# A change to a kernel

A Trainium2 kernel in raw Bass. Each change is traced through the code before it is run; then its result is given, and at the end why.

## The inputs

From the reference program:

~~~python
kernel_name = 'mk_recurrent_d1_jaxref_r8_281d79'
~~~

The reference program's inputs, by name, type and shape:

~~~text
L0_attn_x: float32 [16, 256, 128]
L0_attn_Wq: float32 [128, 128]
L0_attn_Aq: float32 [128, 8]
L0_attn_Bq: float32 [8, 128]
L0_attn_Wk: float32 [128, 128]
L0_attn_Ak: float32 [128, 8]
L0_attn_Bk: float32 [8, 128]
L0_attn_Wv: float32 [128, 128]
L0_attn_Av: float32 [128, 8]
L0_attn_Bv: float32 [8, 128]
L0_attn_Wp: float32 [128, 128]
L0_ffn_W1: float32 [8, 128, 512]
L0_ffn_b1: float32 [8, 512]
L0_ffn_W2: float32 [8, 512, 128]
L0_ffn_b2: float32 [8, 128]
L0_ffn_Wr: float32 [128, 8]
L0_ffn_br: float32 [8]
~~~

## The kernel

This version passes the check below. Parts that the changes do not touch are left out, as marked.

~~~python
from contextlib import ExitStack
import numpy as np
import concourse.bass as bass
import concourse.mybir as mybir
F32 = mybir.dt.float32
BF16 = mybir.dt.bfloat16
I32 = mybir.dt.int32
U32 = mybir.dt.uint32
ALU = mybir.AluOpType
ACT = mybir.ActivationFunctionType
AX = mybir.AxisListType
P = 128
NB, T, D = 16, 256, 128
NT = NB * T // P
H, DH = 16, 8
NP = H // 2
BLK = 64
NBLK = T // BLK
RANK = 8
LORA_SCALE = 16 / RANK
E, HID = 8, 512
VL = BLK
NC_H = HID // P
W2, NB1, CROW = HID, HID + NC_H * D, HID + NC_H * D + NC_H
WB = CROW + D
SLOT_TILES = (NB * T + E * (P - 1)) // P
ROW, ROW_TOKEN = D + 16, D
SLOT_ROWS = (SLOT_TILES + 3) // 4 * 4
ROWS_PER_P = SLOT_ROWS
EPS = 1e-5
LN_GROUPS = (slice(0, 4), slice(4, 8), slice(8, NT))
NEG = -1e30
PLACES_BOTH = ((2,), (5,), ())
PLACES_Q = ((0, 1), (3,), (4,))
PLACES_K = ((3, 4), (0,), (1,))
COPIES = [len(both) + len(q) + len(k) for both, q, k in zip(PLACES_BOTH, PLACES_Q, PLACES_K)]
PART_BUFS = 4
ROW_STEP = 8
CONST_SLOT, MAX_SLOT = 6, 7
FIRST_MAX, MAX_STEP = ROW_STEP + MAX_SLOT, 2 * ROW_STEP
MAX_PARTS = 4
HALF = 64
STACKS = 4
XT = ((0, 1), (1, 2)) + tuple((b, b + 2) for b in range(2, NB, 2))
NX = len(XT)
XT_OF = {b: m for m, (b0, b1) in enumerate(XT) for b in range(b0, b1)}
NORM_VEC, NORM_ACT = (0, 1), (2, 4, 5)
NORM_POOL = tuple(n for n in range(NT) if n not in NORM_VEC + NORM_ACT)
UNITS = ([(3, (p, p + 1)) for p in range(0, NP, 2)] + [(2, (p, p + 1)) for p in range(0, NP, 2)]
         + [(1, tuple(range(p, p + 4))) for p in (0, 4)] + [(0, tuple(range(NP)))])
NU = len(UNITS)
GROUPS = ((0, 1), (2, 3), (4, 5), (6, 7), (8, 9), (10,))
NG = len(GROUPS)
BURSTS = ((0, 1, 2, 3), (4, 5, 6, 7), (8, 9, 10))
NPV = len(BURSTS)
BURST_OF = {u: n for n, units in enumerate(BURSTS) for u in units}
BURST_AT = {2: (0, 0), 4: (0, 1), 0: (1, 2)}
PROBS = 8
AHEAD = 4
TURN_O, PROJECT, TURN_MAX, TURN_BACK, VALUES_OF, OUT = 1, 1, 2, 3, 3, 4
FIRST_SCATTER = NG + 2
FIRST_TILE = FIRST_SCATTER + NT + 3
TURNS = list(range(FIRST_TILE, FIRST_TILE + SLOT_TILES))
PLACES = [divmod(g, NG) for g in TURNS + [TURNS[-1] + 1]]
TILES_AT = {place: (t,) for t, place in enumerate(PLACES)}
SCATTER_AT = {divmod(FIRST_SCATTER + n, NG): n for n in range(NT)}
QUADS = (SLOT_TILES + 3) // 4
ROWS_PLACE = divmod(FIRST_TILE - 1, NG)
TURN_AT = {PLACES[max(4 * q - 2, 0)]: q for q in range(1, QUADS)} | {ROWS_PLACE: 0}
ROWS_AT = {PLACES[4 * q - 6]: q for q in range(2, QUADS)}
ZERO_CHUNKS = 5
CLEAR_AT = {(0, 0): 0, (0, 1): 1, (0, 2): 2, (0, 4): 3, (0, 5): 4}
EXPERT_AT = {(1 + e // 2, 4 + e % 2): e for e in range(E)}
K_ON_ACT = 2
CROW_AT = (5, 1)
CROW_SPREAD_AT = (5, 2)
XT_AT = {(0, g): (2 * g + 3, 2 * g + 4) for g in range((NX - 3) // 2)}
LOGITS_AT = {(0, g + 1): ms for (_, g), ms in XT_AT.items()}
CHOOSE_AT, COUNT_AT, RANK_AT = (0, 4), (0, 5), (1, 0)
CHUNK = 4
CHUNKS = NT // CHUNK
FIRST_LOAD = TURNS[-1] + 3
LOAD_AT = {divmod(FIRST_LOAD + c, NG): c for c in range(CHUNKS)}
GATE_AT = {divmod(FIRST_LOAD + 2 + c, NG): c for c in range(CHUNKS)}
PRODUCT_AT = {divmod(i * NG + g + 1, NG): c for (i, g), c in GATE_AT.items()}
GATED_AT = {max(divmod(i * NG + g + 1, NG), (2 * c + 3, 0)): c for (i, g), c in PRODUCT_AT.items() if c < CHUNKS - 1}
POOL_ADDS = 4
STORE_AT = {divmod(i * NG + g + 2, NG): c for (i, g), c in GATED_AT.items()}
def bank_uses():
    vec, act = [], []
# ... lines 91 to 104 left out
    for i in range(NB):
        for g, units in enumerate(GROUPS):
# ... lines 107 to 125 left out
                act.append(("counts",))
            if (i, g) == RANK_AT:
                vec.append(("rank",))
            if (i, g) == CROW_AT:
                vec.append(("crow",))
            if (i, g) == CROW_SPREAD_AT:
                vec += [("crow", 0), ("crow", 1)]
# ... lines 133 to 142 left out
VEC, ACTS = bank_uses()
def program(nc, x, w_dense, lora, br, b1, w_experts, const_f32, const_bf16, const_rows, zero_rows, out):
    x_tiles = x.rearrange("b (j p) d -> p (b j) d", p=P)
    out_tiles = out.rearrange("b (j p) d -> p (b j) d", p=P)
    xs_dram = nc.dram_tensor("sorted_rows", [SLOT_ROWS * P, ROW], F32).ap()
    y_dram = nc.dram_tensor("expert_rows", [(NT + SLOT_ROWS) * P, D], F32).ap()
    y_tiles = y_dram[0:NT * P].rearrange("(n p) d -> p n d", p=P)
    const_bf16, const_rows, zero_rows = (a.bitcast(BF16) for a in (const_bf16, const_rows, zero_rows))
    ctx = ExitStack()
    with ctx:
        def sb(name, shape, dt=F32):
            return ctx.enter_context(nc.sbuf_tensor(name, shape, dt))
        def sem(name):
            return ctx.enter_context(nc.semaphore(name))
        banks = [ctx.enter_context(nc.psum_tensor(f"bank{i}", [P, 512], F32)) for i in range(8)]
        vec_bank, act_bank, pv_bank = banks[0:4], banks[4:7], banks[7]
        cf = sb("cf", [P, 2 * P + 64 + NT + ROWS_PER_P])
        ident_f = cf[:, 0:P]
        ones_f = cf[:, P:2 * P]
        iota8 = cf[:, 2 * P:2 * P + 8]
        iota_tile = cf[0:1, 2 * P + 8:2 * P + 8 + SLOT_TILES]
        of_half = cf[:, 2 * P + 50:2 * P + 52]
        token_ids = cf[:, 2 * P + 64:2 * P + 64 + NT]
        spare_ids = cf[:, 2 * P + 64 + NT:]
        cb = sb("cb", [P, 2 * BLK + 2 * P + 2 * (NT + 1) * E + 2], BF16)
        mask_qk = cb[:, 0:BLK]
        mask_kq = cb[:, BLK:2 * BLK]
# ... lines 170 to 185 left out
        b1_cols = sb("b1_cols", [P, E, NC_H, E])
        zeros = sb("zeros", [P, D])
        x_all = sb("x_all", [P, NT, D])
        rows_all = sb("rows_all", [P, NT, ROW])
        xn_all = rows_all[:, :, 0:D]
        xnT_all = sb("xnT_all", [P, NB, T])
        s_all = xnT_all[:, :, :].rearrange("p b (j d) -> p (b j) d", d=D)
        stats = sb("stats", [P, NT, 6])
# ... lines 194 to 197 left out
        logits = sb("logits", [P, NT, E])
        onehot_b = sb("onehot_b", [P, NT, E], BF16)
        tile_counts = sb("tile_counts", [P, 2, P], BF16)
        r32 = sb("r32", [P, 4, NT])
        r8 = sb("r8", [P, 8, E])
        r8i = sb("r8i", [P, 2, E], I32)
        slot_of = sb("slot_of", [P, NT], U32)
        te_cmp = sb("te_cmp", [1, SLOT_TILES, E])
        te_f = sb("te_f", [1, 2, SLOT_TILES])
        tile_expert = sb("tile_expert", [1, SLOT_TILES], I32)
# ... lines 208 to 221 left out
        w_all = sb("w_all", [P, E, WB])
        w_slots = sb("w_slots", [P, 3, WB])
        w_slot = [w_slots[:, r] for r in range(3)]
        xs_slot = sb("xs_slot", [P, 2, 4, ROW])
        token_of = sb("token_of", [P, SLOT_ROWS], U32)
        xsT_slot = sb("xsT_slot", [P, 2, 4, P])
        crow_diag = hT[0:E, :, :, :].rearrange("p r c k -> p (r c k)").rearrange("p (e d) -> p e d", e=E)
        clear_src = w_all[:, :, :].rearrange("p e f -> p (e f)")[:, 0:ROWS_PER_P * ROW].rearrange("p (r d) -> p r d", d=ROW)
        rt = xs_slot[:, :, :, :].rearrange("p r j d -> p (r j d)")[:, 0:3 * NT * E].rearrange("p (c n) -> p c n", c=3)
        y_slot = sb("y_slot", [P, 3, D])
        y_tok = xn_all
        gate_e = [w_slot[r][:, 0:CHUNK * D].rearrange("p (j d) -> p j d", d=D) for r in range(2)]
        names = """x_in0 x_in1 x_in2 x_in3 x_in4 dense_in ident_in masks_in biases_in zero_src zero_rows_src zeros_out lora_ps w_eff_done experts_in
            var_done std_done nmr_done dve_seq xn_vec xn_pool xn_act lg_done part1_done part2_done part3_done
            q1_out0 q1_out1 q1_out2 q1_out3 q2_out0 q2_out1 q2_out2 q2_out3 q3_out0 q3_out1 q3_out2 q3_out3 nmax_zero max_zeroed0 max_zeroed1
            const_rows_in vd_zero vd_one onehot_done counts_done slots_done tile_expert_done scattered row_pads ids_done spare_src tokens_kept
            max_in0 max_in1 nmax1 nmax_r nmax2 nmax3
            v_half_done pv_ps oT_done rz_done b1_done b1_cols_done crow_diag_done
            w_done xs_in0 xs_in1 y_out0 y_out1 y_out2
            gathered0 gathered1 gathered2 gathered3 gathered4 gathered5 gathered6 gathered7 tanh_done gate_done gated_done
            added added_vec last_done stored""".split()
        S = {n: sem(n) for n in names}
        vec_full, vec_empty = ([sem(f"vec_{n}{k}") for k in range(4)] for n in ("full", "empty"))
        act_full, act_empty = ([sem(f"act_{n}{k}") for k in range(3)] for n in ("full", "empty"))
        def wait(eng, name, value):
            if value > 0:
                eng.wait_ge(S[name], value)
# ... lines 249 to 251 left out
        def wait_vec_full(eng, *key):
            k, use = VEC[key]
            eng.wait_ge(vec_full[k], use + 1)
            return vec_bank[k], vec_empty[k]
        def wait_act_full(eng, *key):
            k, use = ACTS[key]
            eng.wait_ge(act_full[k], use + 1)
            return act_bank[k], act_empty[k]
        def wait_vec_emptied(eng, *key):
            k, use = VEC[key]
            eng.wait_ge(vec_empty[k], use + 1)
        def wait_act_emptied(eng, *key):
            k, use = ACTS[key]
            eng.wait_ge(act_empty[k], use + 1)
        def store_q(eng, b, part):
            eng.wait_ge(S[f"part{part + 1}_done"], b + 1)
            for c in PLACES_Q[part]:
                eng.dma_start(q_all[c::ROW_STEP, b % STACKS], parts[:, b % PART_BUFS, part, 0]).then_inc(S[f"q{part + 1}_out{b % PART_BUFS}"], 16)
        def store_k(eng, b, part):
            eng.wait_ge(S[f"part{part + 1}_done"], b + 1)
            for c in PLACES_K[part]:
                eng.dma_start(k_all[c::ROW_STEP, b % STACKS], parts[:, b % PART_BUFS, part, 1]).then_inc(S[f"q{part + 1}_out{b % PART_BUFS}"], 16)
        block = ctx.enter_context(nc.Block())
        @block.sync
        def _(sp):
# ... lines 277 to 285 left out
            def clear_max_rows(b):
                wait_act_emptied(sp, "scores", b - STACKS, NU - 1)
                sp.dma_start(q_all[FIRST_MAX::MAX_STEP, b % STACKS], zero_rows.rearrange("x (p t) -> x p t", p=NP)).then_inc(S[f"max_zeroed{b % 2}"], 16)
            def store_both(b, part):
                sp.wait_ge(S[f"part{part + 1}_done"], b + 1)
                for c in PLACES_BOTH[part]:
                    sp.dma_start(qk_all[c::ROW_STEP, b % STACKS].rearrange("x p s t -> x p (s t)"),
                                 parts[:, b % PART_BUFS, part].rearrange("p s t -> p (s t)")).then_inc(S[f"q{part + 1}_out{b % PART_BUFS}"], 16)
            def load_max_rows(b):
                wait_act_emptied(sp, "nmax", b)
                sp.dma_start(q_all[FIRST_MAX::MAX_STEP, b % STACKS], nmaxT[b % 2][:, :]).then_inc(S[f"max_in{b % 2}"], 16)
            def clear_rows(c):
                if c == 0:
                    sp.wait_ge(S["zero_rows_src"], 1)
                rows = ROWS_PER_P // ZERO_CHUNKS
                sp.dma_start(xs_dram.rearrange("(p n r) d -> p n (r d)", p=P, n=ZERO_CHUNKS)[:, c],
                             clear_src[:, c * rows:(c + 1) * rows].rearrange("p r d -> p (r d)")).then_inc(S["zeros_out"], 16)
            for b in range(AHEAD):
                for part in range(3):
                    store_both(b, part)
# ... lines 306 to 308 left out
            load_max_rows(0)
            def load_expert(e):
                sp.dma_start(w_all[:, e, 0:NB1], w_experts[e]).then_inc(S["experts_in"], 16)
            def load_rows(q):
                tiles = min(4, SLOT_TILES - 4 * q)
                if q == 0:
                    sp.wait_ge(S["scattered"], 16 * NT)
                if q >= 2:
                    k, use = ACTS["rows", q - 2]
                    sp.wait_ge(act_full[k], use + 1)
                    sp.wait_ge(S["tokens_kept"], q - 1)
                sp.dma_start(xs_slot[:, q % 2, 0:tiles, :],
                             xs_dram[4 * q * P:(4 * q + tiles) * P].rearrange("(j p) d -> p j d", p=P)).then_inc(S[f"xs_in{q % 2}"], 16)
            def load_y(c):
                if c == 0:
                    for r in range(3):
                        sp.wait_ge(S[f"y_out{r}"], 16 * (SLOT_TILES // 3))
                tiles = slice(CHUNK * c, CHUNK * (c + 1))
                sp.dma_start(y_tok[:, tiles, :], y_tiles[:, tiles, :]).then_inc(S[f"gathered{c}"], 16)
# ... lines 328 to 334 left out
            for i in range(NB):
                for g in range(NG):
# ... lines 337 to 346 left out
                        if i > 0 and i + 3 < NB:
                            store_q(sp, i + 3, 2)
                            store_k(sp, i + 3, 2)
                    if (i, g) in CLEAR_AT:
                        clear_rows(CLEAR_AT[i, g])
                    if (i, g) in EXPERT_AT:
                        if EXPERT_AT[i, g] == 0:
                            sp.wait_ge(S["zeros_out"], 16 * ZERO_CHUNKS)
                        load_expert(EXPERT_AT[i, g])
                    if (i, g) == ROWS_PLACE:
                        load_rows(0)
                        load_rows(1)
                    if (i, g) in ROWS_AT:
                        load_rows(ROWS_AT[i, g])
                    if (i, g) in LOAD_AT:
                        load_y(LOAD_AT[i, g])
                    if (i, g) in STORE_AT:
# ... lines 364 to 373 left out
        def _(pool):
            pool.memset(zeros[:, :], 0.0).then_inc(S["zero_src"], 1)
            for r in range(2):
                pool.memset(v_diag[r][:, :, :, :], 0.0).then_inc(S["vd_zero"], 1)
            for r in range(2):
                pool.memset(nmax[r][:, :, :, :], 0.0).then_inc(S["nmax_zero"], 1)
            pool.memset(rows_all[:, :, D:], 0.0).then_inc(S["row_pads"], 1)
            pool.wait_ge(S["vd_zero"], 2)
            pool.wait_ge(S["ident_in"], 16)
            for r in range(2):
                pool.tensor_copy(v_halves[r][:, :, :, DH], of_half.unsqueeze(1).to_broadcast([P, NBLK * NP, 2])).then_inc(S["vd_one"], 1)
            pool.wait_ge(S["row_pads"], 1)
            pool.tensor_copy(rows_all[:, :, ROW_TOKEN].bitcast(U32), token_ids).then_inc(S["ids_done"], 1)
            def clear_rows():
                pool.memset(clear_src, 0.0).then_inc(S["spare_src"], 1)
                pool.wait_ge(S["spare_src"], 1)
                pool.tensor_copy(clear_src[:, :, ROW_TOKEN].bitcast(U32), spare_ids).then_inc(S["zero_rows_src"], 1)
            def third_part(b):
                r = b % PART_BUFS
                wait(pool, f"q3_out{r}", 16 * COPIES[2] * (b // PART_BUFS))
                pool.wait_ge(S["part2_done"], b + 1)
                pool.tensor_tensor(parts[:, r, 2], rem[:, b % 2], parts[:, r, 1], ALU.subtract).then_inc(S["part3_done"], 1)
            def normalise(n):
                pool.tensor_scalar(xn_all[:, n, :], x_all[:, n, :], rstd[:, n:n + 1], nmr[:, n:n + 1], ALU.mult, ALU.add).then_inc(S["xn_pool"], 1)
            def scatter(n):
                pool.indirect_dma_start(xs_dram[:, :], bass.IndirectOffsetOnAxis(slot_of[:, n:n + 1], axis=0),
                                        rows_all[:, n, :], None).then_inc(S["scattered"], 16)
            def keep_tokens(q):
                pool.wait_ge(S[f"xs_in{q % 2}"], 16 * (q // 2 + 1))
                tiles = min(4, SLOT_TILES - 4 * q)
                pool.tensor_copy(token_of[:, 4 * q:4 * q + tiles], xs_slot[:, q % 2, 0:tiles, ROW_TOKEN].bitcast(U32)).then_inc(S["tokens_kept"], 1)
            def scatter_y(t):
                wait_vec_emptied(pool, "y", t)
                pool.wait_ge(S["tokens_kept"], t // 4 + 1)
                pool.indirect_dma_start(y_dram[:, :], bass.IndirectOffsetOnAxis(token_of[:, t:t + 1], axis=0),
                                        y_slot[:, t % 3, :], None).then_inc(S[f"y_out{t % 3}"], 16)
            def add_x(c):
                pool.wait_ge(S["gated_done"], c + 1)
                tiles = slice(CHUNK * c, CHUNK * (c + 1))
                pool.tensor_tensor(y_tok[:, tiles, :], y_tok[:, tiles, :], x_all[:, tiles, :], ALU.add).then_inc(S["added"], 1)
            pool.wait_ge(S["nmr_done"], 1)
            normalise(3)
            clear_rows()
            third_part(0)
            pool.wait_ge(S["nmr_done"], 2)
            normalise(6)
# ... lines 420 to 425 left out
                normalise(n)
            for i in range(NB):
                for g, units in enumerate(GROUPS):
                    if (i, g) in SCATTER_AT:
                        n = SCATTER_AT[i, g]
                        if n == 0:
                            pool.wait_ge(S["ids_done"], 1)
                            pool.wait_ge(S["slots_done"], 1)
                            pool.wait_ge(S["zeros_out"], 16 * ZERO_CHUNKS)
                            pool.wait_ge(S["xn_vec"], len(NORM_VEC))
                            pool.wait_ge(S["xn_pool"], len(NORM_POOL))
                            pool.wait_ge(S["xn_act"], len(NORM_ACT))
                        wait_act_full(pool, "scores", i, units[0])
                        scatter(n)
                    if g == PROJECT + 1 and i + AHEAD < NB:
                        third_part(i + AHEAD)
                    if (i, g) in TURN_AT:
                        keep_tokens(TURN_AT[i, g])
                    for t in TILES_AT.get((i, g), ()):
                        if t > 0:
                            scatter_y(t - 1)
# ... lines 447 to 449 left out
        def _(act):
            act.dma_start(lora_sb, lora).then_inc(S["dense_in"], 16)
            act.dma_start(dense[:, :], w_dense).then_inc(S["dense_in"], 16)
            act.wait_ge(S["zero_src"], 1)
            act.activation(ln[:, 7, 0:1], zeros[:, 0:1], ACT.Sqrt)
            def load_const_rows(j):
                act.dma_start(qk_all[CONST_SLOT + j::ROW_STEP].rearrange("x b p s t -> x b (p s t)"),
                              const_rows[j].unsqueeze(1).to_broadcast([P // ROW_STEP, STACKS, 2 * NP * T])).then_inc(S["const_rows_in"], 16)
            load_const_rows(0)
            def deviation(group):
# ... lines 460 to 462 left out
            def normalise(n):
                act.wait_ge(S["nmr_done"], 1 if n < 4 else 2)
                act.activation(xn_all[:, n, :], x_all[:, n, :], ACT.Identity, bias=nmr[:, n:n + 1], scale=rstd[:, n:n + 1]).then_inc(S["xn_act"], 1)
            def keep_xT(m):
                b0, b1 = XT[m]
                bank, emptied = wait_act_full(act, "xT", m)
                act.activation(xnT_all[:, b0:b1, :].rearrange("p b t -> p (b t)"), bank[:, 0:(b1 - b0) * T], ACT.Copy).then_inc(emptied, 1)
# ... lines 470 to 539 left out
            def turn_rows(q):
                bank, emptied = wait_act_full(act, "rows", q)
                tiles = min(4, SLOT_TILES - 4 * q)
                act.activation(xsT_slot[:, q % 2, 0:tiles, :].rearrange("p j k -> p (j k)"), bank[:, 0:tiles * P], ACT.Copy).then_inc(emptied, 1)
            def copy_weights(t):
                e = act.value_load(tile_expert[0:1, t:t + 1], min_val=0, max_val=E - 1)
                if t >= 3:
                    wait_vec_emptied(act, "y", t - 3)
                act.activation(w_slot[t % 3], w_all[:, bass.ds(e, 1), :].rearrange("p o f -> p (o f)"), ACT.Copy).then_inc(S["w_done"], 1)
# ... lines 549 to 553 left out
            for i in range(NB):
                for g, units in enumerate(GROUPS):
# ... lines 556 to 577 left out
                    if (i, g) == ROWS_PLACE:
                        act.wait_ge(S["tile_expert_done"], 1)
                        act.wait_ge(S["b1_done"], 1)
                        act.wait_ge(S["experts_in"], 16 * E)
                        for h in range(2):
                            wait_vec_emptied(act, "crow", h)
                        copy_weights(0)
                    for m in XT_AT.get((i, g), ()):
                        keep_xT(m)
                    if (i, g) == COUNT_AT:
# ... lines 588 to 598 left out
        def _(dve):
            seq = [0]
            def then(ins):
                seq[0] += 1
                ins.then_inc(S["dve_seq"], 1)
                dve.wait_ge(S["dve_seq"], seq[0])
# ... lines 605 to 626 left out
            def normalise(n):
                dve.tensor_scalar(xn_all[:, n, :], x_all[:, n, :], rstd[:, n:n + 1], nmr[:, n:n + 1], ALU.mult, ALU.add).then_inc(S["xn_vec"], 1)
# ... lines 629 to 645 left out
            dve.tensor_scalar(w_eff[:, 0, :], w_eff[:, 0, :], float(DH) ** -0.5, None, ALU.mult).then_inc(S["w_eff_done"], 1)
# ... lines 647 to 694 left out
                dve.tensor_tensor(onehot_b[:, :, :], iota3, r32[:, 1, :].unsqueeze(2).to_broadcast(shape), ALU.is_equal).then_inc(S["onehot_done"], 1)
# ... lines 696 to 705 left out
            def token_slots():
                bank, emptied = wait_vec_full(dve, "rank")
                dve.tensor_tensor(m3[1], bank[:, 0:NT * E].rearrange("p (n e) -> p n e", e=E),
                                  r8[:, 4, :].unsqueeze(1).to_broadcast(shape), ALU.add).then_inc(emptied, 1)
                wait_vec_emptied(dve, "rank")
                then(dve.tensor_tensor(m3[2], m3[1], onehot_b[:, :, :], ALU.mult))
                then(dve.tensor_reduce(r32[:, 3, :], m3[2], AX.X, ALU.add))
                dve.tensor_copy(slot_of[:, :], r32[:, 3, :]).then_inc(S["slots_done"], 1)
            def tile_experts():
                te_shape = [1, SLOT_TILES, E]
                then(dve.tensor_tensor(te_cmp[:, :, :], iota_tile.unsqueeze(2).to_broadcast(te_shape),
                                       r8[0:1, 2, :].unsqueeze(1).to_broadcast(te_shape), ALU.is_ge))
                then(dve.tensor_reduce(te_f[:, 0, :], te_cmp[:, :, :], AX.X, ALU.add))
                then(dve.tensor_scalar(te_f[:, 1, :], te_f[:, 0, :], float(E - 1), None, ALU.min))
                dve.tensor_copy(tile_expert[:, :], te_f[:, 1, :]).then_inc(S["tile_expert_done"], 1)
            def bias_columns():
                dve.wait_ge(S["biases_in"], 32)
                dve.tensor_scalar(w_all[:, :, NB1:CROW], b1_sb[:, :, :], -1.0, None, ALU.mult).then_inc(S["b1_done"], 1)
                then(dve.tensor_scalar(b1_cols[:, :, :, :], b1_sb[:, :, :].unsqueeze(3).to_broadcast([P, E, NC_H, E]), 0.0, None, ALU.max))
                flat = b1_cols[:, :, :, :].rearrange("p e c k -> p (e c k)")
                for c in range(NC_H):
                    dve.tensor_copy(flat[:, c * E::NC_H * E + 1][:, 0:E], b1_sb[:, :, c]).then_inc(S["b1_cols_done"], 1)
# ... lines 728 to 765 left out
            def crow_to_diag():
                bank, emptied = wait_vec_full(dve, "crow")
                dve.tensor_tensor(crow_diag, bank[0:E, 0:D].unsqueeze(1).to_broadcast([E, E, D]),
                                  ident_f[0:E, 0:E].unsqueeze(2).to_broadcast([E, E, D]), ALU.mult).then_inc(emptied, 1)
# ... lines 770 to 780 left out
            def add_x(c, tiles):
                dve.wait_ge(S["gated_done"], c + 1)
                dve.tensor_tensor(y_tok[:, tiles, :], y_tok[:, tiles, :], x_all[:, tiles, :], ALU.add).then_inc(S["added_vec"], 1)
            for i in range(NB):
                for g, units in enumerate(GROUPS):
# ... lines 786 to 800 left out
                    if (i, g) == RANK_AT:
                        segments()
                        token_slots()
                    if (i, g) == (2, 1):
                        tile_experts()
                    if (i, g) == (2, 3):
                        bias_columns()
                    if (i, g) == CROW_AT:
                        crow_to_diag()
                    if (i, g) == CROW_SPREAD_AT:
# ... lines 811 to 836 left out
        def _(pe):
            def begin_vec(*key):
                k, use = VEC[key]
                if use > 0:
                    pe.wait_ge(vec_empty[k], use)
                return vec_bank[k], vec_full[k]
            def begin_act(*key):
                k, use = ACTS[key]
                if use > 0:
                    pe.wait_ge(act_empty[k], use)
                return act_bank[k], act_full[k]
# ... lines 848 to 859 left out
                for sem_name, tiles in (("xn_vec", NORM_VEC), ("xn_act", NORM_ACT), ("xn_pool", NORM_POOL)):
# ... lines 861 to 890 left out
            def count_tiles():
                pe.wait_ge(S["onehot_done"], 1)
                bank, full = begin_act("counts")
                oh = onehot_b[:, :, :].rearrange("p n e -> p (n e)")
                for h in range(2):
                    last = pe.matmul(bank[:, h:h + 1], oh[:, h * P:(h + 1) * P], one_b, start=(h == 0), stop=True, skip_group_check=True)
                last.then_inc(full, 1)
            def rank():
                wait_act_emptied(pe, "counts")
                bank, full = begin_vec("rank")
                pe.matmul(bank[:, 0:NT * E], before_b, onehot_b[:, :, :].rearrange("p n e -> p (n e)"), start=True, stop=False,
                          skip_group_check=True)
                for h in range(2):
                    for c0, c1 in ((0, NT * E), (NT * E, (NT + 1) * E)):
                        last = pe.matmul(bank[:, c0:c1], tile_counts[:, h, :], later_b[:, h, c0:c1], start=False, stop=(h == 1), skip_group_check=True)
                last.then_inc(full, 1)
            def stack_ready(b):
                for part in range(3):
                    pe.wait_ge(S[f"q{part + 1}_out{b % PART_BUFS}"], 16 * COPIES[part] * (b // PART_BUFS + 1))
                if b >= STACKS:
                    pe.wait_ge(S[f"max_zeroed{b % 2}"], 16 * ((b - STACKS) // 2 + 1))
# ... lines 912 to 1006 left out
                                     start=(j == 0), stop=True, skip_group_check=True)
                last.then_inc(full, 1)
            def turn_rows(q):
                pe.wait_ge(S[f"xs_in{q % 2}"], 16 * (q // 2 + 1))
                bank, full = begin_act("rows", q)
                for j in range(min(4, SLOT_TILES - 4 * q)):
                    last = pe.transpose(bank[:, j * P:(j + 1) * P], xs_slot[:, q % 2, j, 0:D], ident_f)
                last.then_inc(full, 1)
            def hidden(t):
                pe.wait_ge(S["w_done"], t + 1)
                wait_act_emptied(pe, "rows", t // 4)
                bank, full = begin_vec("hidden", t)
                for c in range(NC_H):
# ... lines 1020 to 1029 left out
            def constant_rows():
                pe.wait_ge(S["experts_in"], 16 * E)
                pe.wait_ge(S["b1_cols_done"], NC_H)
                bank, full = begin_vec("crow")
                for e in range(E):
                    for c in range(NC_H):
                        pe.matmul(bank[0:E, 0:D], b1_cols[:, e, c, :], w_all[:, e, W2 + c * D:W2 + (c + 1) * D], start=(e == 0 and c == 0), stop=False)
                pe.matmul(bank[0:E, 0:D], ones_f[0:E, 0:E], b2_sb, start=False, stop=True).then_inc(full, 1)
# ... lines 1038 to 1064 left out
            for i in range(NB):
                for g, units in enumerate(GROUPS):
# ... lines 1067 to 1089 left out
                        count_tiles()
                    if (i, g) == RANK_AT:
                        rank()
                    if (i, g) == CROW_AT:
                        constant_rows()
                    if (i, g) == CROW_SPREAD_AT:
                        spread_rows(0)
# ... lines 1097 to 1108 left out
def shape_constants():
    def bf16_bits(a):
        u = np.asarray(a, np.float32).view(np.uint32)
        return ((u + 0x7fff + ((u >> 16) & 1)) >> 16).astype(np.uint16)
    def value(bits):
        return (bits.astype(np.uint32) << 16).view(np.float32)
    f = np.zeros((P, 2 * P + 64 + NT + ROWS_PER_P), np.float32)
    f[:, 0:P] = np.eye(P)
    f[:, P:2 * P] = 1.0
    f[:, 2 * P:2 * P + E] = np.arange(E) - E
    f[:, 2 * P + 8:2 * P + 8 + SLOT_TILES] = np.arange(SLOT_TILES)
    f[0:BLK, 2 * P + 50] = 1
    f[BLK:, 2 * P + 51] = 1
    f[:, 2 * P + 64:2 * P + 64 + NT] = np.arange(P)[:, None] + P * np.arange(NT)
    f[:, 2 * P + 64 + NT:] = NT * P + np.arange(P * ROWS_PER_P).reshape(P, ROWS_PER_P)
    i, j = np.arange(P)[:, None] % BLK, np.arange(BLK)[None, :]
    n, m = np.arange(P)[:, None], np.arange(P)[None, :]
    rows, columns = np.arange(NT * E)[:, None], np.arange((NT + 1) * E)[None, :]
# ... lines 1127 to 1142 left out
    rows = np.stack([a.reshape(2, 2 * DH, NP, T) for a in (q, k)], axis=3).reshape(2, 2 * DH, 2 * NP * T)
    return f, bf16_bits(b), bf16_bits(rows)
def kernel(L0_attn_x, L0_attn_Wq, L0_attn_Aq, L0_attn_Bq, L0_attn_Wk, L0_attn_Ak, L0_attn_Bk, L0_attn_Wv, L0_attn_Av,
# ... lines 1146 to 1169 left out
    args = [nc.dram_tensor(n, a.shape, mybir.dt.from_np(a.dtype), kind="ExternalInput").ap() for n, a in arrays.items()]
    out = nc.dram_tensor("out", (NB, T, D), F32, kind="ExternalOutput").ap()
# ... lines 1172 to 1175 left out
~~~

## The check

Each version is built for the chip and then run in the instruction-level simulator with its race detector on. The run must end, and the outputs must be finite and agree with the reference within bounds. A version can fail by a data race, a semaphore race, a deadlock, NaN or inf, wrong values, a read of memory that it has not written, or a refusal by the build. The simulator fills memory that was never written with NaN and refuses most reads of bytes that still belong to an earlier tile. The race detector takes semaphore waits and drains, with what follows from them, as order. Queue order serves between TensorE's matmuls and transposes, except in the row-tile case below; on another engine it does not order a compute instruction's write after an earlier compute instruction's read, whatever the distance. It also counts as data races, when nothing orders them, two engines on one PSUM bank and 32-partition quadrant, reads included; two matmuls from different row tiles of one tiling mode into one bank and quadrant; and two Pool instructions in which different Q7 cores both read or both write the same 16 partitions, the cores being counted from each operand's start partition. A wait on an engine's compute instruction covers its earlier compute instructions. Most reads of SBUF or PSUM bytes last written under another tensor's name are refused, padding included.

## Change 1, to the kernel above

~~~diff
--- before.py
+++ after.py
@@ -24,9 +24,7 @@
 W2, NB1, CROW = HID, HID + NC_H * D, HID + NC_H * D + NC_H
 WB = CROW + D
 SLOT_TILES = (NB * T + E * (P - 1)) // P
-ROW, ROW_TOKEN = D + 16, D
 SLOT_ROWS = (SLOT_TILES + 3) // 4 * 4
-ROWS_PER_P = SLOT_ROWS
 EPS = 1e-5
 LN_GROUPS = (slice(0, 4), slice(4, 8), slice(8, NT))
 NEG = -1e30
@@ -58,28 +56,30 @@
 PROBS = 8
 AHEAD = 4
 TURN_O, PROJECT, TURN_MAX, TURN_BACK, VALUES_OF, OUT = 1, 1, 2, 3, 3, 4
-FIRST_SCATTER = NG + 2
-FIRST_TILE = FIRST_SCATTER + NT + 3
-TURNS = list(range(FIRST_TILE, FIRST_TILE + SLOT_TILES))
-PLACES = [divmod(g, NG) for g in TURNS + [TURNS[-1] + 1]]
+ROWS_TURN = 2 * NG + 4
+TILE_OFFSETS = (1, 2, 4, 5)
+TURNS = [ROWS_TURN + t // 4 * NG + TILE_OFFSETS[t % 4] for t in range(SLOT_TILES + 1)]
+PLACES = [divmod(g, NG) for g in TURNS]
 TILES_AT = {place: (t,) for t, place in enumerate(PLACES)}
-SCATTER_AT = {divmod(FIRST_SCATTER + n, NG): n for n in range(NT)}
 QUADS = (SLOT_TILES + 3) // 4
-ROWS_PLACE = divmod(FIRST_TILE - 1, NG)
-TURN_AT = {PLACES[max(4 * q - 2, 0)]: q for q in range(1, QUADS)} | {ROWS_PLACE: 0}
-ROWS_AT = {PLACES[4 * q - 6]: q for q in range(2, QUADS)}
-ZERO_CHUNKS = 5
-CLEAR_AT = {(0, 0): 0, (0, 1): 1, (0, 2): 2, (0, 4): 3, (0, 5): 4}
-EXPERT_AT = {(1 + e // 2, 4 + e % 2): e for e in range(E)}
+ROWS_PLACE = divmod(ROWS_TURN, NG)
+TURN_AT = {PLACES[4 * q - 2]: q for q in range(1, QUADS)} | {ROWS_PLACE: 0}
+FETCH_AT = {divmod(ROWS_TURN - 3 + n, NG): (2 * n, 2 * n + 1) for n in range(4)}
+FETCH_AT |= {PLACES[t - 8]: (t,) for t in range(8, SLOT_TILES)}
+EXPERT_AT = {(0, g): g for g in range(NG)} | {(1, 1): 6, (1, 2): 7}
+KEEP_ROWS_AT = {(0, 3): 0, (0, 4): 1, (0, 5): 2, (1, 4): 3}
 K_ON_ACT = 2
-CROW_AT = (5, 1)
-CROW_SPREAD_AT = (5, 2)
+CROW_AT = (2, 2)
+CROW_SPREAD_AT = (2, 3)
 XT_AT = {(0, g): (2 * g + 3, 2 * g + 4) for g in range((NX - 3) // 2)}
 LOGITS_AT = {(0, g + 1): ms for (_, g), ms in XT_AT.items()}
 CHOOSE_AT, COUNT_AT, RANK_AT = (0, 4), (0, 5), (1, 0)
+HOT_AT = {(1, 1): "high", (1, 2): 0, (1, 3): 1, (1, 4): "ids"}
+HOT_VEC, HOT_POOL = (0, 1), (2, 3)
+IDS_AT = (1, 5)
 CHUNK = 4
 CHUNKS = NT // CHUNK
-FIRST_LOAD = TURNS[-1] + 3
+FIRST_LOAD = TURNS[-1] + 2
 LOAD_AT = {divmod(FIRST_LOAD + c, NG): c for c in range(CHUNKS)}
 GATE_AT = {divmod(FIRST_LOAD + 2 + c, NG): c for c in range(CHUNKS)}
 PRODUCT_AT = {divmod(i * NG + g + 1, NG): c for (i, g), c in GATE_AT.items()}
@@ -126,6 +126,8 @@
                 act.append(("counts",))
             if (i, g) == RANK_AT:
                 vec.append(("rank",))
+            if (i, g) == IDS_AT:
+                vec.append(("ids",))
             if (i, g) == CROW_AT:
                 vec.append(("crow",))
             if (i, g) == CROW_SPREAD_AT:
@@ -144,7 +146,8 @@
 def program(nc, x, w_dense, lora, br, b1, w_experts, const_f32, const_bf16, const_rows, zero_rows, out):
     x_tiles = x.rearrange("b (j p) d -> p (b j) d", p=P)
     out_tiles = out.rearrange("b (j p) d -> p (b j) d", p=P)
-    xs_dram = nc.dram_tensor("sorted_rows", [SLOT_ROWS * P, ROW], F32).ap()
+    xn_dram = nc.dram_tensor("normalised_rows", [NT * P, D], F32).ap()
+    xn_tiles = xn_dram.rearrange("(n p) d -> p n d", p=P)
     y_dram = nc.dram_tensor("expert_rows", [(NT + SLOT_ROWS) * P, D], F32).ap()
     y_tiles = y_dram[0:NT * P].rearrange("(n p) d -> p n d", p=P)
     const_bf16, const_rows, zero_rows = (a.bitcast(BF16) for a in (const_bf16, const_rows, zero_rows))
@@ -156,14 +159,17 @@
             return ctx.enter_context(nc.semaphore(name))
         banks = [ctx.enter_context(nc.psum_tensor(f"bank{i}", [P, 512], F32)) for i in range(8)]
         vec_bank, act_bank, pv_bank = banks[0:4], banks[4:7], banks[7]
-        cf = sb("cf", [P, 2 * P + 64 + NT + ROWS_PER_P])
+        cf = sb("cf", [P, 3 * P + 64 + NT + SLOT_ROWS])
         ident_f = cf[:, 0:P]
         ones_f = cf[:, P:2 * P]
         iota8 = cf[:, 2 * P:2 * P + 8]
         iota_tile = cf[0:1, 2 * P + 8:2 * P + 8 + SLOT_TILES]
         of_half = cf[:, 2 * P + 50:2 * P + 52]
-        token_ids = cf[:, 2 * P + 64:2 * P + 64 + NT]
-        spare_ids = cf[:, 2 * P + 64 + NT:]
+        iota_slot = cf[:, 2 * P + 8:2 * P + 8 + SLOT_ROWS]
+        place1 = cf[:, 2 * P + 52:2 * P + 53]
+        tile_ids = cf[:, 2 * P + 64:2 * P + 64 + NT]
+        spare_ids = cf[:, 2 * P + 64 + NT:2 * P + 64 + NT + SLOT_ROWS]
+        iota_row = cf[:, 2 * P + 64 + NT + SLOT_ROWS:]
         cb = sb("cb", [P, 2 * BLK + 2 * P + 2 * (NT + 1) * E + 2], BF16)
         mask_qk = cb[:, 0:BLK]
         mask_kq = cb[:, BLK:2 * BLK]
@@ -186,8 +192,7 @@
         b1_cols = sb("b1_cols", [P, E, NC_H, E])
         zeros = sb("zeros", [P, D])
         x_all = sb("x_all", [P, NT, D])
-        rows_all = sb("rows_all", [P, NT, ROW])
-        xn_all = rows_all[:, :, 0:D]
+        xn_all = sb("xn_all", [P, NT, D])
         xnT_all = sb("xnT_all", [P, NB, T])
         s_all = xnT_all[:, :, :].rearrange("p b (j d) -> p (b j) d", d=D)
         stats = sb("stats", [P, NT, 6])
@@ -198,10 +203,11 @@
         logits = sb("logits", [P, NT, E])
         onehot_b = sb("onehot_b", [P, NT, E], BF16)
         tile_counts = sb("tile_counts", [P, 2, P], BF16)
-        r32 = sb("r32", [P, 4, NT])
+        r32 = sb("r32", [P, 6, NT])
+        r32i = sb("r32i", [P, 2, NT], I32)
+        r40 = sb("r40", [P, 2, SLOT_ROWS])
         r8 = sb("r8", [P, 8, E])
         r8i = sb("r8i", [P, 2, E], I32)
-        slot_of = sb("slot_of", [P, NT], U32)
         te_cmp = sb("te_cmp", [1, SLOT_TILES, E])
         te_f = sb("te_f", [1, 2, SLOT_TILES])
         tile_expert = sb("tile_expert", [1, SLOT_TILES], I32)
@@ -222,22 +228,25 @@
         w_all = sb("w_all", [P, E, WB])
         w_slots = sb("w_slots", [P, 3, WB])
         w_slot = [w_slots[:, r] for r in range(3)]
-        xs_slot = sb("xs_slot", [P, 2, 4, ROW])
+        xs_slot = sb("xs_slot", [P, 2, 4, D])
+        from_row = sb("from_row", [P, SLOT_ROWS], U32)
         token_of = sb("token_of", [P, SLOT_ROWS], U32)
         xsT_slot = sb("xsT_slot", [P, 2, 4, P])
         crow_diag = hT[0:E, :, :, :].rearrange("p r c k -> p (r c k)").rearrange("p (e d) -> p e d", e=E)
-        clear_src = w_all[:, :, :].rearrange("p e f -> p (e f)")[:, 0:ROWS_PER_P * ROW].rearrange("p (r d) -> p r d", d=ROW)
+        w_flat = w_slots[:, :, :].rearrange("p r f -> p (r f)")
+        row_hot = w_flat[:, 0:NT * P // 2].bitcast(BF16).rearrange("p (n m) -> p n m", m=P)
+        tile_hot = w_flat[:, NT * P // 2:NT * P // 2 + NT * SLOT_ROWS].bitcast(BF16).rearrange("p (n c h) -> p n c h", c=2, h=SLOT_ROWS)
         rt = xs_slot[:, :, :, :].rearrange("p r j d -> p (r j d)")[:, 0:3 * NT * E].rearrange("p (c n) -> p c n", c=3)
         y_slot = sb("y_slot", [P, 3, D])
         y_tok = xn_all
         gate_e = [w_slot[r][:, 0:CHUNK * D].rearrange("p (j d) -> p j d", d=D) for r in range(2)]
-        names = """x_in0 x_in1 x_in2 x_in3 x_in4 dense_in ident_in masks_in biases_in zero_src zero_rows_src zeros_out lora_ps w_eff_done experts_in
+        names = """x_in0 x_in1 x_in2 x_in3 x_in4 dense_in ident_in masks_in biases_in zero_src lora_ps w_eff_done experts_in
             var_done std_done nmr_done dve_seq xn_vec xn_pool xn_act lg_done part1_done part2_done part3_done
             q1_out0 q1_out1 q1_out2 q1_out3 q2_out0 q2_out1 q2_out2 q2_out3 q3_out0 q3_out1 q3_out2 q3_out3 nmax_zero max_zeroed0 max_zeroed1
-            const_rows_in vd_zero vd_one onehot_done counts_done slots_done tile_expert_done scattered row_pads ids_done spare_src tokens_kept
+            const_rows_in vd_zero vd_one onehot_done slots_done tile_hot_done row_hot_vec row_hot_pool rows_done tokens_done rows_kept tile_expert_done
             max_in0 max_in1 nmax1 nmax_r nmax2 nmax3
             v_half_done pv_ps oT_done rz_done b1_done b1_cols_done crow_diag_done
-            w_done xs_in0 xs_in1 y_out0 y_out1 y_out2
+            w_done xs_in0 xs_in1 xs_in2 xs_in3 xs_in4 xs_in5 xs_in6 xs_in7 y_out0 y_out1 y_out2
             gathered0 gathered1 gathered2 gathered3 gathered4 gathered5 gathered6 gathered7 tanh_done gate_done gated_done
             added added_vec last_done stored""".split()
         S = {n: sem(n) for n in names}
@@ -294,12 +303,12 @@
             def load_max_rows(b):
                 wait_act_emptied(sp, "nmax", b)
                 sp.dma_start(q_all[FIRST_MAX::MAX_STEP, b % STACKS], nmaxT[b % 2][:, :]).then_inc(S[f"max_in{b % 2}"], 16)
-            def clear_rows(c):
+            def keep_rows(c):
                 if c == 0:
-                    sp.wait_ge(S["zero_rows_src"], 1)
-                rows = ROWS_PER_P // ZERO_CHUNKS
-                sp.dma_start(xs_dram.rearrange("(p n r) d -> p n (r d)", p=P, n=ZERO_CHUNKS)[:, c],
-                             clear_src[:, c * rows:(c + 1) * rows].rearrange("p r d -> p (r d)")).then_inc(S["zeros_out"], 16)
+                    sp.wait_ge(S["xn_vec"], len(NORM_VEC))
+                    sp.wait_ge(S["xn_act"], len(NORM_ACT))
+                sp.wait_ge(S["xn_pool"], len([n for n in NORM_POOL if n < 8 * (c + 1)]))
+                sp.dma_start(xn_tiles[:, 8 * c:8 * (c + 1), :], xn_all[:, 8 * c:8 * (c + 1), :]).then_inc(S["rows_kept"], 16)
             for b in range(AHEAD):
                 for part in range(3):
                     store_both(b, part)
@@ -309,16 +318,6 @@
             load_max_rows(0)
             def load_expert(e):
                 sp.dma_start(w_all[:, e, 0:NB1], w_experts[e]).then_inc(S["experts_in"], 16)
-            def load_rows(q):
-                tiles = min(4, SLOT_TILES - 4 * q)
-                if q == 0:
-                    sp.wait_ge(S["scattered"], 16 * NT)
-                if q >= 2:
-                    k, use = ACTS["rows", q - 2]
-                    sp.wait_ge(act_full[k], use + 1)
-                    sp.wait_ge(S["tokens_kept"], q - 1)
-                sp.dma_start(xs_slot[:, q % 2, 0:tiles, :],
-                             xs_dram[4 * q * P:(4 * q + tiles) * P].rearrange("(j p) d -> p j d", p=P)).then_inc(S[f"xs_in{q % 2}"], 16)
             def load_y(c):
                 if c == 0:
                     for r in range(3):
@@ -347,17 +346,10 @@
                         if i > 0 and i + 3 < NB:
                             store_q(sp, i + 3, 2)
                             store_k(sp, i + 3, 2)
-                    if (i, g) in CLEAR_AT:
-                        clear_rows(CLEAR_AT[i, g])
                     if (i, g) in EXPERT_AT:
-                        if EXPERT_AT[i, g] == 0:
-                            sp.wait_ge(S["zeros_out"], 16 * ZERO_CHUNKS)
                         load_expert(EXPERT_AT[i, g])
-                    if (i, g) == ROWS_PLACE:
-                        load_rows(0)
-                        load_rows(1)
-                    if (i, g) in ROWS_AT:
-                        load_rows(ROWS_AT[i, g])
+                    if (i, g) in KEEP_ROWS_AT:
+                        keep_rows(KEEP_ROWS_AT[i, g])
                     if (i, g) in LOAD_AT:
                         load_y(LOAD_AT[i, g])
                     if (i, g) in STORE_AT:
@@ -377,17 +369,10 @@
                 pool.memset(v_diag[r][:, :, :, :], 0.0).then_inc(S["vd_zero"], 1)
             for r in range(2):
                 pool.memset(nmax[r][:, :, :, :], 0.0).then_inc(S["nmax_zero"], 1)
-            pool.memset(rows_all[:, :, D:], 0.0).then_inc(S["row_pads"], 1)
             pool.wait_ge(S["vd_zero"], 2)
             pool.wait_ge(S["ident_in"], 16)
             for r in range(2):
                 pool.tensor_copy(v_halves[r][:, :, :, DH], of_half.unsqueeze(1).to_broadcast([P, NBLK * NP, 2])).then_inc(S["vd_one"], 1)
-            pool.wait_ge(S["row_pads"], 1)
-            pool.tensor_copy(rows_all[:, :, ROW_TOKEN].bitcast(U32), token_ids).then_inc(S["ids_done"], 1)
-            def clear_rows():
-                pool.memset(clear_src, 0.0).then_inc(S["spare_src"], 1)
-                pool.wait_ge(S["spare_src"], 1)
-                pool.tensor_copy(clear_src[:, :, ROW_TOKEN].bitcast(U32), spare_ids).then_inc(S["zero_rows_src"], 1)
             def third_part(b):
                 r = b % PART_BUFS
                 wait(pool, f"q3_out{r}", 16 * COPIES[2] * (b // PART_BUFS))
@@ -395,16 +380,22 @@
                 pool.tensor_tensor(parts[:, r, 2], rem[:, b % 2], parts[:, r, 1], ALU.subtract).then_inc(S["part3_done"], 1)
             def normalise(n):
                 pool.tensor_scalar(xn_all[:, n, :], x_all[:, n, :], rstd[:, n:n + 1], nmr[:, n:n + 1], ALU.mult, ALU.add).then_inc(S["xn_pool"], 1)
-            def scatter(n):
-                pool.indirect_dma_start(xs_dram[:, :], bass.IndirectOffsetOnAxis(slot_of[:, n:n + 1], axis=0),
-                                        rows_all[:, n, :], None).then_inc(S["scattered"], 16)
-            def keep_tokens(q):
-                pool.wait_ge(S[f"xs_in{q % 2}"], 16 * (q // 2 + 1))
-                tiles = min(4, SLOT_TILES - 4 * q)
-                pool.tensor_copy(token_of[:, 4 * q:4 * q + tiles], xs_slot[:, q % 2, 0:tiles, ROW_TOKEN].bitcast(U32)).then_inc(S["tokens_kept"], 1)
+            def row_onehot(c):
+                for n in range(8 * c, 8 * (c + 1)):
+                    pool.tensor_scalar(row_hot[:, n, :], iota_row, r32[:, 5, n:n + 1], None, ALU.is_equal).then_inc(S["row_hot_pool"], 1)
+            def fetch_rows(t):
+                q = t // 4
+                if t == 0:
+                    pool.wait_ge(S["rows_done"], 1)
+                    pool.wait_ge(S["rows_kept"], 16 * 4)
+                if q >= 2:
+                    wait_act_full(pool, "rows", q - 2)
+                pool.indirect_dma_start(xs_slot[:, q % 2, t % 4, :], None, xn_dram[:, :],
+                                        bass.IndirectOffsetOnAxis(from_row[:, t:t + 1], axis=0)).then_inc(S[f"xs_in{t % 8}"], 16)
             def scatter_y(t):
                 wait_vec_emptied(pool, "y", t)
-                pool.wait_ge(S["tokens_kept"], t // 4 + 1)
+                if t == 0:
+                    pool.wait_ge(S["tokens_done"], 1)
                 pool.indirect_dma_start(y_dram[:, :], bass.IndirectOffsetOnAxis(token_of[:, t:t + 1], axis=0),
                                         y_slot[:, t % 3, :], None).then_inc(S[f"y_out{t % 3}"], 16)
             def add_x(c):
@@ -413,7 +404,6 @@
                 pool.tensor_tensor(y_tok[:, tiles, :], y_tok[:, tiles, :], x_all[:, tiles, :], ALU.add).then_inc(S["added"], 1)
             pool.wait_ge(S["nmr_done"], 1)
             normalise(3)
-            clear_rows()
             third_part(0)
             pool.wait_ge(S["nmr_done"], 2)
             normalise(6)
@@ -426,21 +416,15 @@
                 normalise(n)
             for i in range(NB):
                 for g, units in enumerate(GROUPS):
-                    if (i, g) in SCATTER_AT:
-                        n = SCATTER_AT[i, g]
-                        if n == 0:
-                            pool.wait_ge(S["ids_done"], 1)
-                            pool.wait_ge(S["slots_done"], 1)
-                            pool.wait_ge(S["zeros_out"], 16 * ZERO_CHUNKS)
-                            pool.wait_ge(S["xn_vec"], len(NORM_VEC))
-                            pool.wait_ge(S["xn_pool"], len(NORM_POOL))
-                            pool.wait_ge(S["xn_act"], len(NORM_ACT))
-                        wait_act_full(pool, "scores", i, units[0])
-                        scatter(n)
                     if g == PROJECT + 1 and i + AHEAD < NB:
                         third_part(i + AHEAD)
-                    if (i, g) in TURN_AT:
-                        keep_tokens(TURN_AT[i, g])
+                    if (i, g) == (1, 1):
+                        pool.wait_ge(S["slots_done"], 1)
+                        for c in HOT_POOL:
+                            row_onehot(c)
+                    for t in FETCH_AT.get((i, g), ()):
+                        wait_act_full(pool, "scores", i, units[t % 2 if t < 8 else 0])
+                        fetch_rows(t)
                     for t in TILES_AT.get((i, g), ()):
                         if t > 0:
                             scatter_y(t - 1)
@@ -581,6 +565,7 @@
                         act.wait_ge(S["experts_in"], 16 * E)
                         for h in range(2):
                             wait_vec_emptied(act, "crow", h)
+                        wait_vec_full(act, "ids")
                         copy_weights(0)
                     for m in XT_AT.get((i, g), ()):
                         keep_xT(m)
@@ -710,7 +695,30 @@
                 wait_vec_emptied(dve, "rank")
                 then(dve.tensor_tensor(m3[2], m3[1], onehot_b[:, :, :], ALU.mult))
                 then(dve.tensor_reduce(r32[:, 3, :], m3[2], AX.X, ALU.add))
-                dve.tensor_copy(slot_of[:, :], r32[:, 3, :]).then_inc(S["slots_done"], 1)
+                then(dve.tensor_copy(r32i[:, 0, :], r32[:, 3, :]))
+                then(dve.tensor_scalar(r32i[:, 1, :], r32i[:, 0, :], P.bit_length() - 1, None, ALU.arith_shift_right))
+                then(dve.tensor_copy(r32[:, 4, :], r32i[:, 1, :]))
+                dve.scalar_tensor_tensor(r32[:, 5, :], r32[:, 4, :], -float(P), r32[:, 3, :], ALU.mult, ALU.add).then_inc(S["slots_done"], 1)
+            def tile_onehot():
+                hot = [P, NT, SLOT_ROWS]
+                then(dve.tensor_tensor(tile_hot[:, :, 0, :], iota_slot.unsqueeze(1).to_broadcast(hot),
+                                       r32[:, 4, :].unsqueeze(2).to_broadcast(hot), ALU.is_equal))
+            def tile_numbers():
+                then(dve.tensor_tensor(tile_hot[:, :, 1, :], tile_hot[:, :, 0, :], tile_ids.unsqueeze(2).to_broadcast([P, NT, SLOT_ROWS]), ALU.mult))
+                dve.tensor_scalar(tile_hot[:, :, 0, :], tile_hot[:, :, 0, :], place1, None, ALU.mult).then_inc(S["tile_hot_done"], 1)
+            def row_onehot(c):
+                dve.wait_ge(S["slots_done"], 1)
+                tiles = slice(8 * c, 8 * (c + 1))
+                dve.tensor_tensor(row_hot[:, tiles, :], iota_row.unsqueeze(1).to_broadcast([P, 8, P]),
+                                  r32[:, 5, tiles].unsqueeze(2).to_broadcast([P, 8, P]), ALU.is_equal).then_inc(S["row_hot_vec"], 1)
+            def keep_ids():
+                bank, emptied = wait_vec_full(dve, "ids")
+                then(dve.tensor_copy(r40[:, 0, :], bank[:, 0:SLOT_ROWS]))
+                dve.scalar_tensor_tensor(r40[:, 1, :], bank[:, SLOT_ROWS:2 * SLOT_ROWS], float(P), r40[:, 0, :], ALU.mult, ALU.add).then_inc(emptied, 1)
+                wait_vec_emptied(dve, "ids")
+                dve.tensor_scalar(from_row[:, :], r40[:, 1, :], -1.0, 0.0, ALU.add, ALU.max).then_inc(S["rows_done"], 1)
+                then(dve.scalar_tensor_tensor(r40[:, 0, :], r40[:, 1, :], 0.0, spare_ids, ALU.is_equal, ALU.mult))
+                dve.scalar_tensor_tensor(token_of[:, :], r40[:, 1, :], -1.0, r40[:, 0, :], ALU.add, ALU.add).then_inc(S["tokens_done"], 1)
             def tile_experts():
                 te_shape = [1, SLOT_TILES, E]
                 then(dve.tensor_tensor(te_cmp[:, :, :], iota_tile.unsqueeze(2).to_broadcast(te_shape),
@@ -801,10 +809,19 @@
                     if (i, g) == RANK_AT:
                         segments()
                         token_slots()
-                    if (i, g) == (2, 1):
+                    if (i, g) == (0, 2):
+                        bias_columns()
+                    if (i, g) in HOT_AT:
+                        if HOT_AT[i, g] == "high":
+                            tile_onehot()
+                        elif HOT_AT[i, g] == "ids":
+                            tile_numbers()
+                        else:
+                            row_onehot(HOT_AT[i, g])
+                    if (i, g) == IDS_AT:
+                        keep_ids()
+                    if (i, g) == (2, 0):
                         tile_experts()
-                    if (i, g) == (2, 3):
-                        bias_columns()
                     if (i, g) == CROW_AT:
                         crow_to_diag()
                     if (i, g) == CROW_SPREAD_AT:
@@ -904,6 +921,17 @@
                     for c0, c1 in ((0, NT * E), (NT * E, (NT + 1) * E)):
                         last = pe.matmul(bank[:, c0:c1], tile_counts[:, h, :], later_b[:, h, c0:c1], start=False, stop=(h == 1), skip_group_check=True)
                 last.then_inc(full, 1)
+            def slot_tokens():
+                pe.wait_ge(S["tile_hot_done"], 1)
+                bank, full = begin_vec("ids")
+                for n in range(NT):
+                    if n // 8 in HOT_VEC:
+                        pe.wait_ge(S["row_hot_vec"], n // 8 + 1)
+                    else:
+                        pe.wait_ge(S["row_hot_pool"], n + 1 - 8 * len(HOT_VEC))
+                    last = pe.matmul(bank[:, 0:2 * SLOT_ROWS], row_hot[:, n, :], tile_hot[:, n].rearrange("p c h -> p (c h)"),
+                                     start=(n == 0), stop=(n == NT - 1))
+                last.then_inc(full, 1)
             def stack_ready(b):
                 for part in range(3):
                     pe.wait_ge(S[f"q{part + 1}_out{b % PART_BUFS}"], 16 * COPIES[part] * (b // PART_BUFS + 1))
@@ -1007,9 +1035,9 @@
                                      start=(j == 0), stop=True, skip_group_check=True)
                 last.then_inc(full, 1)
             def turn_rows(q):
-                pe.wait_ge(S[f"xs_in{q % 2}"], 16 * (q // 2 + 1))
                 bank, full = begin_act("rows", q)
                 for j in range(min(4, SLOT_TILES - 4 * q)):
+                    pe.wait_ge(S[f"xs_in{(4 * q + j) % 8}"], 16 * (q // 2 + 1))
                     last = pe.transpose(bank[:, j * P:(j + 1) * P], xs_slot[:, q % 2, j, 0:D], ident_f)
                 last.then_inc(full, 1)
             def hidden(t):
@@ -1090,6 +1118,8 @@
                         count_tiles()
                     if (i, g) == RANK_AT:
                         rank()
+                    if (i, g) == IDS_AT:
+                        slot_tokens()
                     if (i, g) == CROW_AT:
                         constant_rows()
                     if (i, g) == CROW_SPREAD_AT:
@@ -1112,15 +1142,17 @@
         return ((u + 0x7fff + ((u >> 16) & 1)) >> 16).astype(np.uint16)
     def value(bits):
         return (bits.astype(np.uint32) << 16).view(np.float32)
-    f = np.zeros((P, 2 * P + 64 + NT + ROWS_PER_P), np.float32)
+    f = np.zeros((P, 3 * P + 64 + NT + SLOT_ROWS), np.float32)
     f[:, 0:P] = np.eye(P)
     f[:, P:2 * P] = 1.0
     f[:, 2 * P:2 * P + E] = np.arange(E) - E
-    f[:, 2 * P + 8:2 * P + 8 + SLOT_TILES] = np.arange(SLOT_TILES)
+    f[:, 2 * P + 8:2 * P + 8 + SLOT_ROWS] = np.arange(SLOT_ROWS)
+    f[:, 2 * P + 52] = np.arange(P) + 1
     f[0:BLK, 2 * P + 50] = 1
     f[BLK:, 2 * P + 51] = 1
-    f[:, 2 * P + 64:2 * P + 64 + NT] = np.arange(P)[:, None] + P * np.arange(NT)
-    f[:, 2 * P + 64 + NT:] = NT * P + np.arange(P * ROWS_PER_P).reshape(P, ROWS_PER_P)
+    f[:, 2 * P + 64:2 * P + 64 + NT] = np.arange(NT)
+    f[:, 2 * P + 64 + NT:2 * P + 64 + NT + SLOT_ROWS] = NT * P + 1 + np.arange(P * SLOT_ROWS).reshape(P, SLOT_ROWS)
+    f[:, 2 * P + 64 + NT + SLOT_ROWS:] = np.arange(P)
     i, j = np.arange(P)[:, None] % BLK, np.arange(BLK)[None, :]
     n, m = np.arange(P)[:, None], np.arange(P)[None, :]
     rows, columns = np.arange(NT * E)[:, None], np.arange((NT + 1) * E)[None, :]
~~~

### Trace

**Step 1. The hunks in order.**
- Constants: `ROW`, `ROWS_PER_P`, scatter and clear tables go. `ROWS_TURN`, `TILE_OFFSETS`, `FETCH_AT`, `KEEP_ROWS_AT`, `HOT_AT`, `IDS_AT` come. `CROW_AT`, `EXPERT_AT` and `FIRST_LOAD` move earlier.
- `bank_uses`: a new VEC key `("ids",)`.
- DRAM: `sorted_rows` gives way to `normalised_rows`.
- SBUF: `cf` is re-laid, `xn_all` is its own tensor, `r32` has 6 rows, `r32i`, `r40`, `from_row` are new, `slot_of` goes, and `row_hot`/`tile_hot` lie over `w_slots`.
- Semaphores: six new names plus `xs_in2..7`; eight removed, `counts_done` among them.
- SP: `keep_rows` replaces `clear_rows` and `load_rows`.
- Pool: `row_onehot` and `fetch_rows` replace `scatter` and `keep_tokens`.
- ACT: one added wait on `ids`.
- DVE: mod/shift, one-hots, `keep_ids`, and `bias_columns` at (0,2).
- PE: `slot_tokens`, and per-tile waits in `turn_rows`.
- Host constants follow `cf`.

**Step 2. Schedule numbers.** SLOT_TILES = 5112//128 = 39, SLOT_ROWS = 40, QUADS = 10, NG = 6. ROWS_PLACE = (2,4). TURNS are 17, 18, 20, 21, 23, ..., and entry 39 is 16+54+5 = 75, so PLACES[39] = (12,3) and the first `load_y` is turn 77 = (12,5). The last `scatter_y(38)` is at (12,3), and `load_y` waits 16*13 on each of three `y_out`, which is 39 tiles. The old gap between the final place (82) and the load (84) was also 2. The gate tail ends before NB: gate 7 is at turn 86, and the `(2*c+3,0)` clamp gives at most (15,0).

**Step 3. Layout.** `cf` is 256+64+32+40+128 = 520 = 3P+64+NT+SLOT_ROWS. `iota_slot` covers offsets 8..47, `of_half` 50..51, `place1` 52: no overlap. `row_hot` takes 2048 words and `tile_hot` 32*40 = 1280, so 3328 against 3*WB = 3468. SBUF falls: `rows_all` to `xn_all` saves 2048 bytes and `xs_slot` 512, while additions are about 1.5 KiB. `rt` needs 768 of the 1024 words in `xs_slot`. Semaphores number about 105, under the 256 on the core, of which some are reserved.

**Step 4. Is the slot arithmetic right?** `r32i` holds the slot as int, shifted right by 7, copied to `r32[:,4]`. Then `r32[:,5]` = -128*high + slot, the row in the tile. Each dependent pair passes through `then`, and the final one raises `slots_done`. `r32[:,4]` is therefore safe for `tile_onehot` at (1,1). DVE `row_onehot` waits `slots_done` before reading `r32[:,5]`, and so does Pool at (1,1).

**Step 5. Is the inversion by matmul exact?** out[m,(c,h)] sums over p and n the product of row hit and tile hit. Channel 0 carries p+1 (at most 128), channel 1 carries n (at most 31); both are exact in bf16, and one token at most hits each slot. `tile_numbers` makes channel 1 from the 0/1 channel under `then`, and only then scales channel 0 in place by `place1`, so the order is correct. `keep_ids` forms 128*n+p+1, or 0 for an empty slot. `from_row` is max(v-1,0). `token_of` is v-1 for a token, else spare-1, where spare = 4097+40p+h, giving 4096..9215. `y_dram` has 72*128 = 9216 rows; indices are unique and in bounds. Token 128n+p is the row order of `xn_tiles` and `y_tiles` alike.

**Step 6. Order inside `slot_tokens` and `keep_ids`.** PE waits `tile_hot_done`; for n = 0, 8, 15 it waits `row_hot_vec` 1, 2, 2, and for n = 16 and 31 `row_hot_pool` 1 and 16. Pool raises 16 in order of n. One group with start at n = 0 covers 80 columns of one bank; the Trainium skill's PSUM page has the first matmul clear the bits and the others add, which these flags give. In `keep_ids` the second read raises `emptied` and DVE waits on it before reusing `r40`; rewriting `r40[:,0]` thus follows its reader. Each instruction has at most one PSUM input.

**Step 7. Could the alias with `w_slots` race?** ACT writes `w_slot[0]` in `copy_weights(0)` at (2,4), after `wait_vec_full(act, "ids")`. That increment sits on the last PE matmul, itself after every Pool and DVE write. Later copies follow on ACT's own wait. No printed code writes `w_slots` before (1,1), and the one-hots are wholly written before being read. Closed.

**Step 8. Gathers into `xs_slot`.** Fetches 0..7 fall on (2,1)..(2,4), two each, where groups have two units, so `units[t%2]` is in range. t = 0 waits `rows_done` (DVE, after `rt` use) and `rows_kept` 64, which is four DMAs. t = 8 at (2,5) waits rows 0 full, turned at (2,4); t = 38 (q = 9) waits rows 7 full, turned at PLACES[26], with the fetch at PLACES[30]. PE waits `xs_in[(4q+j)%8]` at 16*(q//2+1): fetch t is use t//8 = q//2 on semaphore t%8. Fetch t+8 is issued only after PE read t, so one DMA at a time owns each semaphore. The DMA page warns that shared in-flight counts can mislead; here none are shared.

**Step 9. The DRAM copy of `xn_all`.** `keep_rows(0)` waits all VEC and ACT normalises, then Pool counts for n<8: 3, 6, 7, hence 3; the last chunk needs 27. The counts suit an ascending Pool order; lines 420-425 are partly left out. Even otherwise chunk 3 waits all. Later `load_y` overwrites `xn_all`: SP waits `y_out`, posted by Pool DMAs issued after `rows_kept` 64, so the reads are finished.

**Step 10. Removed waits and earlier experts.** `w_all` no longer serves as `clear_src`, so loading at (0,0) needs no `zeros_out`. `bias_columns` at (0,2) writes columns 1024..1027, the load 0..1023: disjoint. `constant_rows` at (2,2) waits `experts_in` 128 (last load at (1,2)) and `b1_cols_done`. `crow_diag` over `hT` is consumed at (2,3), before `hidden(0)` at (2,5).

**Step 11. Deadlock?** PE at (1,5) needs DVE through (1,4) and Pool through (1,1). Count/choose already have DVE (0,4) feeding PE (0,5). PE's turn 0 at (2,4) needs fetches 0..3, issued by (2,2) behind scores of units 2..5. For q from 2 to 8, turn q at PLACES[4q-2] needs fetch 4q+3 from PLACES[4q-5]. SP's wait on Pool normalises concerns instructions before Pool's loop. No cycle appears in printed lines.

**Step 12. New operands and names.** Pool reads no PSUM, and `token_of` reads follow `tokens_done` at t = 0. Pool waited `ident_in` before `iota_row`; what orders DVE's reads after `ident_in` is left out, as are the `ids` position among hidden VEC uses and any use of `counts_done`. The printed `rank` relies on the counts bank's empty semaphore.

**Step 13. Forecast.** No fault follows from a printed line. The riskiest new access is the one-hot storage under `w_slots`, closed by `wait_vec_full(act, "ids")`. Residual risk lies in unseen ordering and operand handling. A pass is expected.

Verdict before the run: it passes the check (chance of passing: 83 in 100).

### Result

The version passed the check. It also gave the right result on a Trainium2 chip.

## Why change 1 passed

A near version failed with a semaphore race:

~~~text
SemaphoreRace: PE (I-5103) waits for semaphore $165 xs_in0 >= 16, which can be met by Pool (I-518) (incremented it to 16) and also by Pool (I-533) (incremented it to 64): on hardware the wait may pass after either.
~~~

From that version to this one:

~~~diff
--- before.py
+++ after.py
@@ -65,6 +65,5 @@
 ROWS_PLACE = divmod(ROWS_TURN, NG)
 TURN_AT = {PLACES[4 * q - 2]: q for q in range(1, QUADS)} | {ROWS_PLACE: 0}
-FETCH_AT = {divmod(ROWS_TURN - 3, NG): (0, 1), divmod(ROWS_TURN - 2, NG): (2, 3)}
-FETCH_AT |= {divmod(ROWS_TURN - 1 + j, NG): (4 + j,) for j in range(4)}
+FETCH_AT = {divmod(ROWS_TURN - 3 + n, NG): (2 * n, 2 * n + 1) for n in range(4)}
 FETCH_AT |= {PLACES[t - 8]: (t,) for t in range(8, SLOT_TILES)}
 EXPERT_AT = {(0, g): g for g in range(NG)} | {(1, 1): 6, (1, 2): 7}
@@ -248,5 +247,5 @@
             max_in0 max_in1 nmax1 nmax_r nmax2 nmax3
             v_half_done pv_ps oT_done rz_done b1_done b1_cols_done crow_diag_done
-            w_done xs_in0 xs_in1 y_out0 y_out1 y_out2
+            w_done xs_in0 xs_in1 xs_in2 xs_in3 xs_in4 xs_in5 xs_in6 xs_in7 y_out0 y_out1 y_out2
             gathered0 gathered1 gathered2 gathered3 gathered4 gathered5 gathered6 gathered7 tanh_done gate_done gated_done
             added added_vec last_done stored""".split()
@@ -393,5 +392,5 @@
                     wait_act_full(pool, "rows", q - 2)
                 pool.indirect_dma_start(xs_slot[:, q % 2, t % 4, :], None, xn_dram[:, :],
-                                        bass.IndirectOffsetOnAxis(from_row[:, t:t + 1], axis=0)).then_inc(S[f"xs_in{q % 2}"], 16)
+                                        bass.IndirectOffsetOnAxis(from_row[:, t:t + 1], axis=0)).then_inc(S[f"xs_in{t % 8}"], 16)
             def scatter_y(t):
                 wait_vec_emptied(pool, "y", t)
@@ -425,5 +424,5 @@
                             row_onehot(c)
                     for t in FETCH_AT.get((i, g), ()):
-                        wait_act_full(pool, "scores", i, units[t % 4 // 2 % len(units)])
+                        wait_act_full(pool, "scores", i, units[t % 2 if t < 8 else 0])
                         fetch_rows(t)
                     for t in TILES_AT.get((i, g), ()):
@@ -1037,7 +1036,7 @@
                 last.then_inc(full, 1)
             def turn_rows(q):
-                pe.wait_ge(S[f"xs_in{q % 2}"], 16 * (q // 2 + 1))
                 bank, full = begin_act("rows", q)
                 for j in range(min(4, SLOT_TILES - 4 * q)):
+                    pe.wait_ge(S[f"xs_in{(4 * q + j) % 8}"], 16 * (q // 2 + 1))
                     last = pe.transpose(bank[:, j * P:(j + 1) * P], xs_slot[:, q % 2, j, 0:D], ident_f)
                 last.then_inc(full, 1)
~~~

The easiest place to break was the change from one row load per quad to four gathers, one per tile. In the near version tiles 0..3 all increment `xs_in{q % 2}`, so `xs_in0` climbs from 16 to 64 during quad 0, while PE waits once for `16 * (q // 2 + 1)`, which is 16. The message reports this: the wait by I-5103 can be met by I-518 (to 16) or I-533 (to 64), likely fetches 0 and 3.

The deciding rule, from the message, is that a wait must not be open to an increment that it did not count and that is ordered neither after the wait nor after the increments it counted. The Trainium skill's DMA page supports it: DMAs in flight together can fill each other's count, so each slot needs its own semaphore. A count of 16 could pass before other tiles had landed, a likely hazard on the chip too (near version there: not run).

The passing version uses `S[f"xs_in{t % 8}"]`, and PE waits for `S[f"xs_in{(4 * q + j) % 8}"]` before each transpose. Fetch t+8 follows `wait_act_full(pool, "rows", q - 2)`, so each of the eight semaphores has one gather outstanding. In the kernel before the change a single `dma_start` filled a quad, and the load two quads later waited for `act_full` first.

The trace in hindsight. The forecast was right. Step 8 decided it, matching fetch t, use t//8 and the per-tile wait.

Step 9, "Even otherwise chunk 3 waits all", is false as cover: chunk 0's DMA is issued after only 3 Pool normalises (chunk 3 needs 27), so a later wait cannot protect it. The Pool order there lies in left-out lines. Step 8, "here none are shared", holds only for `xs_in`: four DMAs share `rows_kept`, safe because the wait is for the full 64.

Steps 9 and 12 rested on left-out lines. The pass settles, for this run, the unseen normalise order, the place of `ids` among the bank uses and the removal of `counts_done`.

To carry over. When one DMA with a completion semaphore is split into several that may be in flight together, check that each has its own semaphore or that the wait demands their full total, and that each reuse is ordered after that wait or after the increments it counted.
